# A change to a kernel

A Trainium2 kernel in raw Bass. Each change is traced through the code before it is run; then its result is given, and at the end why.

## The inputs

From the reference program:

~~~python
kernel_name = 'mk_sandwich_d2_jaxref_r8_7ec8b8'
~~~

The reference program's inputs, by name, type and shape:

~~~text
L0_attn_x: float32 [16, 256, 128]
L0_attn_in_proj_w: float32 [128, 512]
L0_attn_conv_w: float32 [256, 4]
L0_attn_conv_b: float32 [256]
L0_attn_x_proj_w: float32 [256, 40]
L0_attn_dt_proj_w: float32 [8, 256]
L0_attn_dt_proj_b: float32 [256]
L0_attn_A_log: float32 [256, 16]
L0_attn_D_param: float32 [256]
L0_attn_out_proj_w: float32 [256, 128]
L0_ffn_wq: float32 [128, 128]
L0_ffn_bq: float32 [128]
L0_ffn_wk: float32 [128, 128]
L0_ffn_bk: float32 [128]
L0_ffn_wv: float32 [128, 128]
L0_ffn_bv: float32 [128]
L0_ffn_wo: float32 [128, 128]
L0_ffn_bo: float32 [128]
L0_ffn_ln1_g: float32 [128]
L0_ffn_ln1_b: float32 [128]
L0_ffn_ln2_g: float32 [128]
L0_ffn_ln2_b: float32 [128]
L0_ffn_wr: float32 [128, 8]
L0_ffn_w1: float32 [8, 128, 512]
L0_ffn_b1: float32 [8, 512]
L0_ffn_w2: float32 [8, 512, 128]
L0_ffn_b2: float32 [8, 128]
L1_attn_W_qkv: float32 [128, 384]
L1_attn_b_qkv: float32 [384]
L1_attn_W_out: float32 [128, 128]
L1_attn_b_out: float32 [128]
L1_ffn_wqkv: float32 [2, 128, 1536]
L1_ffn_q_scale: float32 [2, 64]
L1_ffn_k_scale: float32 [2, 64]
L1_ffn_wo: float32 [2, 512, 128]
L1_ffn_ln_g: float32 [2, 128]
L1_ffn_ln_b: float32 [2, 128]
L1_ffn_w1: float32 [2, 128, 682]
L1_ffn_b1: float32 [2, 682]
L1_ffn_w2: float32 [2, 341, 128]
L1_ffn_b2: float32 [2, 128]
~~~

## The kernel

This version passes the check below. Parts that the changes do not touch are left out, as marked.

~~~python
from contextlib import ExitStack
import numpy as np
import concourse.bass as bass
from concourse import mybir
F32 = mybir.dt.float32
BF16 = mybir.dt.bfloat16
ALU = mybir.AluOpType
ACT = mybir.ActivationFunctionType
AX = mybir.AxisListType
P = 128
NB, T, C = 16, 256, 128
NTOK = NB * T
EPS = 1e-5
def at_least(eng, sem, value):
    if not isinstance(value, int) or value > 0:
        eng.wait_ge(sem, value)
class Steps:
    def __init__(self, eng, sem, per=0):
        self.eng, self.sem, self.per, self.n, self.base = eng, sem, per, 0, 0
# ... lines 20 to 36 left out
    def sem(self, name):
        self.sems.append(self.ctx.enter_context(self.nc.semaphore(f"{self.tag}_{name}")))
        return self.sems[-1]
# ... lines 40 to 49 left out
def layout_mamba(a):
    xp = a["L0_attn_x_proj_w"].reshape(2, P, 40).transpose(1, 0, 2)
    bc = xp[:, :, 8:40]
    sel = np.zeros((96, 32, P), np.float32)
    for k in range(96):
        sel[k, k % 32] = 1.0
    return {
# ... lines 57 to 59 left out
        "xp_w": np.ascontiguousarray(np.concatenate([bc, bc, bc, xp[:, :, 0:8]], axis=2)),
# ... lines 61 to 64 left out
        "sel": sel.astype(mybir.dt.np(BF16)),
        "sel8": np.ascontiguousarray(sel[:, 0:8, :]).astype(mybir.dt.np(BF16)),
# ... lines 67 to 153 left out
            f"qk_scale_{n}": rows(row).reshape(P, 2, 2, 64),
            f"w1p_{n}": w1.reshape(P, 6, P),
            f"w2p_{n}": np.ascontiguousarray(w2.reshape(3, P, C).transpose(1, 0, 2)),
            f"b1p_{n}": np.ascontiguousarray(b1.reshape(6, P).T),
            f"b2_row_{n}": rows(a["L1_ffn_b2"][n]),
            f"ln_g_col_{n}": columns(a["L1_ffn_ln_g"][n]),
            f"ln_b_col_{n}": columns(a["L1_ffn_ln_b"][n]),
        }
    return out
# ... lines 163 to 169 stand in the diff
        m = Arena(nc, ctx, "m")
        ident = m.sb("ident", [P, P])
        in_w = m.sb("in_w", [P, 512])
        convb = m.sb("convb", [P, 256, KC])
        conv_w = m.sb("conv_w", [P, KC, 256])
        conv_b = m.sb("conv_b", [P, H])
        xp_w = m.sb("xp_w", [P, H, 104])
        dt_w = m.sb("dt_w", [P, 256])
        dt_b = m.sb("dt_b", [P, H])
        a_neg = m.sb("a_neg", [P, H, NS])
        d_col = m.sb("d_col", [P, H])
        d_diag = m.sb("d_diag", [P, H, P])
        out_w = m.sb("out_w", [P, H, C])
        sel = m.sb("sel", [96, 32, P], BF16)
# ... lines 184 to 191 left out
        u = [m.sb(f"u{i}", [P, H, GT]) for i in range(2)]
        gz = [m.sb(f"gz{i}", [P, H, GT]) for i in range(2)]
        dt = [m.sb(f"dt{i}", [P, H, SQ, T]) for i in range(2)]
        dtu = [m.sb(f"dtu{i}", [P, H, GT]) for i in range(2)]
        bc = [m.sb(f"bc{i}", [96, GT], BF16) for i in range(2)]
        rest = m.sb("rest", [96, GT])
        mid = m.sb("mid", [96, GT], BF16)
        rest2 = m.sb("rest2", [96, GT])
        dtr = m.sb("dtr", [P, GT])
        e_abs = m.sb("e_abs", [P, H, GT])
        lnp = m.sb("lnp", [P, H, GT])
        da = [m.sb(f"da{i}", [P, H, SQ, T]) for i in range(4)]
        bsb = [m.sb(f"bsb{i}", [P, GT]) for i in range(4)]
        bu = [m.sb(f"bu{i}", [P, H, GT]) for i in range(4)]
        hs = [m.sb(f"hs{i}", [P, H, GT]) for i in range(2)]
        prod = [m.sb(f"prod{i}", [P, H, GT]) for i in range(2)]
        yg = m.sb("yg", [P, H, GT])
# ... lines 209 to 214 left out
        b_ps = [m.ps(f"b_ps{i}") for i in range(2)]
        c_ps = m.ps("c_ps")
        y_ps = [m.ps(f"y_ps{h}") for h in range(H)]
        pr = [m.ps(f"pr{i}") for i in range(2)]
        po = m.ps("po")
        w_in = m.sem("w_in")
        x_in = [m.sem(f"x_in{i}") for i in range(2)]
        x1_out = [m.sem(f"x1_out{i}") for i in range(2)]
        pre_step, post_step, act_step = m.sem("pre_step"), m.sem("post_step"), m.sem("act_step")
        w_ready, a_exp = m.sem("w_ready"), m.sem("a_exp")
        var_ready, rstd_ready, xn_ready = m.sem("var_ready"), m.sem("rstd_ready"), m.sem("xn_ready")
# ... lines 226 to 232 stand in the diff
        NW = 11
        with nc.Block() as block:
            @block.sync
            def _(sp):
                for dst, src in ((ident[:, :], w["ident"]), (in_w[:, :], w["L0_attn_in_proj_w"]),
                                 (convb[:, :, :].rearrange("p d k -> p (d k)"), w["conv_rep"]),
                                 (conv_b[:, :], w["conv_b_col"]),
                                 (xp_w[:, :, :], w["xp_w"]), (dt_w[96:104, :], w["L0_attn_dt_proj_w"]),
                                 (dt_b[:, :], w["dt_b_col"]), (a_neg[:, :, :], w["A_col"]),
                                 (d_col[:, :], w["D_col"]), (out_w[:, :, :], w["out_w"]),
                                 (sel[:, :, :], w["sel"])):
# ... lines 244 to 257 left out
                    sp.wait_ge(x1_out[p], 16 * NG // 2)
            @block.gpsimd
            def _(pool):
                pool.wait_ge(w_ready, 1)
                def pre_rstd(g):
                    pool.wait_ge(var_ready, g + 1)
                    nc.gpsimd.tensor_tensor(rstd[:, :], ve[:, :], mhalf[:, :], ALU.pow).then_inc(rstd_ready, 1)
                def post_rstd(g):
                    pool.wait_ge(ovar_ready, g + 1)
# ... lines 267 to 286 stand in the diff
                    body(2 * k + 2, 0)
                body(NG - 1, 1, last=True)
                post_rstd(NG - 1)
            @block.tensor
            def _(pe):
                pe.wait_ge(w_ready, 1)
                def transposes(g, p):
                    pe.wait_ge(xn_ready, g + 1)
                    at_least(pe, dt_rd, 2 * g - 1)
# ... lines 296 to 314 left out
                def project(g, p):
                    pe.wait_ge(u_sb, 4 * g + 3)
                    for h in range(H):
                        last = pe.matmul(pr[1][0:104, :], xp_w[:, h, :], u[p][:, h, :], start=(h == 0), stop=(h == 1))
                    last.then_inc(bc_mm, 1)
                def step_size(g, p, h):
                    if h == 0:
                        pe.wait_ge(u_sb, 4 * g + 4)
                        pe.wait_ge(bc_hi, 2 * g + 2)
                    else:
                        pe.wait_ge(rest_rd, g + 1)
# ... lines 326 to 336 stand in the diff
                    pe.matmul(c_ps[:, :], sel[:, NS + s, :], bc[p][:, :], start=True, stop=True).then_inc(cc_mm, 1)
                def add_state(g, p, s):
                    n = g * NS + s
                    pe.wait_ge(prod_rd, n + 1)
                    if s == 0:
                        at_least(pe, yg_rd, g)
                    for h in range(H):
                        last = pe.matmul(y_ps[h][:, :], ident[:, :], prod[s % 2][:, h, :], start=(s == 0), stop=False)
                    last.then_inc(y_acc, 1)
                def add_skip(g, p):
                    for h in range(H):
                        last = pe.matmul(y_ps[h][:, :], d_diag[:, h, :], u[p][:, h, :], start=False, stop=True)
                    last.then_inc(y_mm, 1)
                def out_proj(g):
                    pe.wait_ge(yg_rd, g + 1)
                    at_least(pe, on_rd, g)
                    for c in range(NCH):
                        for h in range(H):
                            last = pe.matmul(po[:, c * P:(c + 1) * P], yg[:, h, c * P:(c + 1) * P], out_w[:, h, :],
                                             start=(h == 0), stop=(h == 1))
# ... lines 357 to 367 stand in the diff
                            out_proj(g - 1)
                        if not last:
                            if s == 2:
                                transposes(g + 1, 1 - p)
                            if 3 <= s < 7:
                                inner(g + 1, 1 - p, (s - 3) // 2, range(KC // 2) if s % 2 else range(KC // 2, KC))
                            if s == 7:
                                inner(g + 1, 1 - p, 2)
                                inner(g + 1, 1 - p, 3)
                            if s == 8:
                                project(g + 1, 1 - p)
                            if s == 9:
                                step_size(g + 1, 1 - p, 0)
                                step_size(g + 1, 1 - p, 1)
                    add_state(g, p, NS - 1)
                    add_skip(g, p)
                transposes(0, 0)
                for j in range(4):
                    inner(0, 0, j)
# ... lines 387 to 394 stand in the diff
                    body(2 * k + 2, 0)
                for k in range(0, 1):
                    turns(k)
                with pe.Fori(1, NG // 2 - 1) as k:
                    turns(k)
                body(NG - 1, 1, last=True)
                out_proj(NG - 1)
            @block.scalar
            def _(act):
# ... lines 404 to 406 left out
                def copy_xT(g):
# ... lines 408 to 410 left out
                    nc.scalar.copy(xnT[:, :, KC - 1:], pool_view).then_inc(xT_sb, 1)
# ... lines 412 to 422 left out
                def bc_high(g, p):
                    act.wait_ge(bc_mm, g + 1)
                    at_least(act, cc_mm, NS * (g - 1))
                    nc.scalar.copy(bc[p][:, :], pr[1][0:96, :]).then_inc(bc_hi, 1)
                    at_least(act, dt_mm, 2 * g)
                    nc.scalar.copy(dtr[96:104, :], pr[1][96:104, :]).then_inc(bc_hi, 1)
                def softplus(g, p):
                    own.turn(g)
                    for h in range(H):
                        act.wait_ge(dt_mm, 2 * g + h + 1)
                        own.mark(nc.scalar.activation(e_abs[:, h, :], pr[h][:, :], ACT.Abs, bias=dt_b[:, h:h + 1]))
                    own.settle()
                    own.mark(nc.scalar.activation(e_abs[:, :, :], e_abs[:, :, :], ACT.Exp, scale=-1.0))
                    own.settle()
# ... lines 437 to 451 stand in the diff
                    for s in range(NS):
                        if s + B_AHEAD < NS:
                            b_copy(g, p, s + B_AHEAD)
                        elif not last:
                            b_copy(g + 1, 1 - p, s + B_AHEAD - NS)
                        for h in range(H):
                            if s + AHEAD < NS:
                                decay(g, p, s + AHEAD, h)
                            elif not last:
                                decay(g + 1, 1 - p, s + AHEAD - NS, h)
# ... lines 462 to 477 left out
                for s in range(B_AHEAD):
                    b_copy(0, 0, s)
                for s in range(AHEAD):
                    for h in range(H):
# ... lines 482 to 488 left out
            def _(dve):
# ... lines 490 to 493 left out
                for i in range(4):
                    dve.memset(da[i][:, :, :, 0:1], 0.0)
# ... lines 496 to 499 left out
                for h in range(H):
# ... lines 501 to 503 left out
                def pre_stats(g, p, n):
                    pre_own.turn(g)
                    dve.wait_ge(x_in[p], n)
                    for c in range(NCH):
                        pre_own.mark(dve.bn_stats(stat[:, c, :], xt[:, g, c, :]))
                    pre_own.settle(apart=True)
                    for c in range(NCH):
                        pre_own.mark(dve.bn_aggr(mv[:, c, :], stat[:, c, :]))
                    pre_own.settle()
                    dve.tensor_scalar(ve[:, :], mv[:, :, 1], EPS, None, ALU.add).then_inc(var_ready, 1)
                def pre_norm(g, p):
                    dve.wait_ge(rstd_ready, g + 1)
                    at_least(dve, xT_ps, g)
                    for c in range(NCH):
                        last = dve.tensor_scalar(xn[:, c, :], xt[:, g, c, :], mv[:, c, 0:1], rstd[:, c:c + 1],
                                                 ALU.subtract, ALU.mult)
                    last.then_inc(xn_ready, 1)
                def split(g, p):
                    dve.wait_ge(bc_hi, 2 * g + 2)
                    dve.tensor_tensor(rest[:, :], pr[1][0:96, :], bc[p][:, :], ALU.subtract).then_inc(rest_rd, 1)
                    dve.wait_ge(rest_rd, g + 1)
                    pre_own.mark(dve.tensor_copy(bc[p][32:64, :], rest[32:64, :]))
                    pre_own.mark(dve.tensor_copy(mid[64:96, :], rest[64:96, :]))
                    pre_own.settle()
                    pre_own.mark(dve.tensor_tensor(rest2[64:96, :], rest[64:96, :], mid[64:96, :], ALU.subtract))
                    pre_own.settle()
                    dve.tensor_copy(bc[p][64:96, :], rest2[64:96, :]).then_inc(bc_rd, 1)
                def step_size(g, p, h):
                    dve.wait_ge(ln_sb, g + 1)
                    flat = dt[p][:, h, :, :].rearrange("p q t -> p (q t)")
                    if h == 0:
                        at_least(dve, da_rd, 2 * NS * (g - 1))
                    pre_own.mark(dve.tensor_scalar(flat, pr[h][:, :], dt_b[:, h:h + 1], 0.0, ALU.add, ALU.max))
                    pre_own.settle()
# ... lines 538 to 558 stand in the diff
                def gate(g, p):
                    dve.wait_ge(y_mm, g + 1)
                    at_least(dve, out_mm, g)
                    dve.tensor_tensor(yg[:, 0, :], y_ps[0][:, :], gz[p][:, 0, :], ALU.mult)
                    dve.tensor_tensor(yg[:, 1, :], y_ps[1][:, :], gz[p][:, 1, :], ALU.mult).then_inc(yg_rd, 1)
                def post_stats(g):
                    post_own.turn(g)
                    dve.wait_ge(out_mm, g + 1)
                    for c in range(NCH):
# ... lines 568 to 571 left out
                    post_own.settle()
                    dve.tensor_scalar(ove[:, :], omv[:, :, 1], EPS, None, ALU.add).then_inc(ovar_ready, 1)
                def post_add(g, p, n):
                    dve.wait_ge(orstd_ready, g + 1)
                    for c in range(NCH):
                        ins = dve.tensor_scalar(on[:, c, :], po[:, c * P:(c + 1) * P], omv[:, c, 0:1],
                                                orstd[:, c:c + 1], ALU.subtract, ALU.mult)
                    post_own.mark(ins)
                    post_own.settle()
# ... lines 581 to 615 stand in the diff
                    body(2 * k + 2, 0)
                for k in range(0, 1):
                    turns(k)
                with dve.Fori(1, NG // 2 - 1) as k:
                    turns(k)
                body(NG - 1, 1, last=True)
                gate(NG - 1, 1)
                post_stats(NG - 1)
                post_add(NG - 1, 1, 16 * (NG // 2 - 1))
        m.clear_semaphores()
def phase_attention(nc, w, x1_dram, xa_dram, h2T_dram, logit_dram):
    NH, HD, G, J, HP = 16, 8, 4, 4, 32
    NCH = T // P
    PIECES, LEAD = 4, 6
    MBANK = (1, 1, 1, 0)
    with ExitStack() as ctx:
# ... lines 632 to 638 left out
        g1, b1, g2, b2 = (m.sb(n, [P, 1]) for n in ("g1", "b1", "g2", "b2"))
# ... lines 640 to 648 left out
        v = [m.sb(f"v{i}", [P, NCH, NH, HP]) for i in range(2)]
# ... lines 650 to 652 left out
        rsum = m.sb("rsum", [P, NCH, NH])
        o = m.sb("o", [P, NCH, NH, HD])
# ... lines 655 to 684 left out
        with nc.Block() as block:
            @block.sync
            def _(sp):
# ... lines 688 to 690 left out
                loads = ((ident, "ident"), (wq, "wq_pad"), (wk, "wk_pad"), (bq, "bq_pad"), (bk, "bk_pad"),
                         (wv, "L0_ffn_wv"), (wo, "L0_ffn_wo"), (bv, "bv_row"), (bo, "bo_row"), (wr, "L0_ffn_wr"),
                         (g1, "ln1_g_col"), (b1, "ln1_b_col"), (g2, "ln2_g_col"), (b2, "ln2_b_col"))
# ... lines 694 to 731 left out
            def _(pe):
# ... lines 733 to 842 left out
                def body(b, p, first=False, last=0):
                    q = 1 - p
                    for t in range(8):
                        def between():
                            if t > 0:
                                weigh(b, p, t - 1)
                            elif not first:
# ... lines 850 to 852 left out
                        elif last < 2:
# ... lines 854 to 886 left out
                        if t == 6:
                            if not first:
                                if last < 1:
                                    pe.wait_ge(hT_sb, b + 3)
                                elif last < 2:
# ... lines 892 to 933 left out
            def _(act):
# ... lines 935 to 949 left out
                def heads_out(b):
                    act.wait_ge(pv_mm, 8 * (b + 1))
                    at_least(act, oq_mm, b)
                    for h in range(2):
                        nc.scalar.copy(oT[:, 2 * h:2 * h + 2, :], o_ps[:, 2 * h:2 * h + 2, :]).then_inc(oT_sb, 1)
                def out_copy(b):
                    act.wait_ge(o2_mm, b + 1)
                    at_least(act, wo_mm, b)
                    nc.scalar.copy(oT2[:, :], flat[0][:, 0:T]).then_inc(o2_sb, 1)
                def h2_affine(b, p, stored):
# ... lines 960 to 962 left out
                    nc.scalar.activation(h2T[p][:, :], flat[1][:, 0:T], ACT.Identity, bias=b2[:, 0:1],
# ... lines 964 to 998 left out
            def _(dve):
# ... lines 1000 to 1006 left out
                s = float(HD) ** -0.5
# ... lines 1008 to 1010 left out
                for i in range(2):
                    ins = dve.memset(v[i][:, :, :, HD:HD + 1], 1.0)
# ... lines 1013 to 1041 left out
                def k_bias(b, p):
                    dve.wait_ge(k_mm, b + 1)
                    at_least(dve, s2_mm, 8 * (b - 1))
                    dve.tensor_tensor(kT[p][:, :, :], ms[:, :, :], bk[:, :].unsqueeze(2).to_broadcast([P, G, T]), ALU.add).then_inc(k_sb, 1)
                def v_bias(b, p):
                    dve.wait_ge(v_mm, b + 1)
                    at_least(dve, pv_mm, 8 * (b - 1))
                    src = flat[0][:, 0:T].rearrange("p (c h d) -> p c h d", c=NCH, h=NH)
                    for c in range(NCH):
                        ins = dve.tensor_tensor(v[p][:, c, :, 0:HD], src[:, c, :, :],
                                                bv[:, :].rearrange("p (h d) -> p h d", h=NH), ALU.add)
                    ins.then_inc(v_sb, 1)
                def row_max(b, t):
# ... lines 1055 to 1057 left out
                    dst = mpad[:, c, g, :].rearrange("p (j r) -> p j r", r=HP)[:, :, HD]
# ... lines 1059 to 1062 left out
                def normalise(b):
# ... lines 1064 to 1066 left out
                    for c in range(NCH):
                        src = flat[c].rearrange("p (h r) -> p h r", r=HP)
                        out.mark(dve.reciprocal(rsum[:, c, :], src[:, :, HD]))
                    out.settle()
                    for c in range(NCH):
                        src = flat[c].rearrange("p (h r) -> p h r", r=HP)
                        ins = dve.tensor_tensor(o[:, c, :, :], src[:, :, 0:HD],
                                                rsum[:, c, :].unsqueeze(2).to_broadcast([P, NH, HD]), ALU.mult)
                    ins.then_inc(o_rd, 1)
                def residual(b, p, stored):
# ... lines 1077 to 1079 left out
                    out.mark(dve.tensor_tensor(ob[:, :, :], src, bo[:, :].unsqueeze(1).to_broadcast([P, NCH, C]), ALU.add))
# ... lines 1081 to 1102 left out
                def body(b, p, first=False, last=0):
                    q = 1 - p
                    for t in range(8):
# ... lines 1106 to 1134 left out
                        elif last < 2:
# ... lines 1136 to 1169 left out
def phase_experts(nc, w, x1_dram, xa_dram, h2T_dram, logit_dram, x2_dram):
    NE, FD, NF, CAP = 8, 512, 4, NTOK // 4
    NG, GT, NCH = 8, 512, 4
# ... lines 1173 to 1175 left out
    hv = h2T_dram.rearrange("p (g t) -> g p t", t=GT)
    with ExitStack() as ctx:
# ... lines 1178 to 1186 left out
        b2 = m.sb("b2", [NE, C])
        sel = m.sb("sel", [96, NE, P], BF16)
# ... lines 1189 to 1199 left out
        rest, mid, rest2 = m.sb("rest", [96, GT]), m.sb("mid", [96, GT], BF16), m.sb("rest2", [96, GT])
        hg = [m.sb(f"hg{i}", [P, GT]) for i in range(2)]
        xg = [m.sb(f"xg{i}", [P, NCH, C]) for i in range(2)]
        ag = [m.sb(f"ag{i}", [P, NCH, C]) for i in range(2)]
        hr = [m.sb(f"hr{i}", [P, NF, GT]) for i in range(2)]
        gb = [m.sb(f"gb{i}", [P, GT]) for i in range(2)]
        yw = m.sb("yw", [P, GT])
        acc = [m.sb(f"acc{i}", [P, GT]) for i in range(2)]
# ... lines 1208 to 1225 left out
        with nc.Block() as block:
            @block.sync
            def _(sp):
                sp.dma_start(lg[:, :, :], logit_dram).then_inc(l_in, 16)
                for dst, name in ((ident, "ident"), (upto, "upto"), (ones, "ones"), (order, "order"),
                                  (fresh, "fresh"), (w1, "w1"), (w2, "w2"), (b1, "b1"), (b2, "L0_ffn_b2"), (sel, "sel8")):
# ... lines 1232 to 1254 left out
            def _(pe):
# ... lines 1256 to 1278 left out
                def gates(g, e):
                    n = g * NE + e
                    at_least(pe, gb_sb, n)
                    pe.matmul(gb_ps[:, :], sel[:, e, :], gs[:, bass.ds(g * GT, GT)], start=True, stop=True).then_inc(gb_mm, 1)
# ... lines 1283 to 1293 left out
                def bias(g):
                    at_least(pe, r_rd, g - 1)
                    pe.matmul(ms[:, :], b2[:, :], gT[:, bass.ds(g * GT, GT)], start=True, stop=True).then_inc(b2_mm, 1)
# ... lines 1297 to 1301 left out
                def body(g, p, first=False):
                    for e in range(NE):
# ... lines 1304 to 1306 left out
                        for f in range(NF):
# ... lines 1308 to 1310 left out
                            elif not first:
# ... lines 1312 to 1324 left out
            def _(act):
                act.wait_ge(top_d, 1)
                nc.scalar.activation(pb[:, :, :], lg2[:, :, :], ACT.Exp).then_inc(pb_e, 1)
                for g in range(NG):
                    act.wait_ge(gT_mm, g + 1)
                    nc.scalar.copy(gs[:, g * GT:(g + 1) * GT], h_ps[g % 2][0:96, :]).then_inc(gT_sb, 1)
                    nc.scalar.copy(gT[:, g * GT:(g + 1) * GT], h_ps[g % 2][0:NE, :]).then_inc(gT_cp, 1)
# ... lines 1332 to 1337 left out
                def gate_copy(g, e):
# ... lines 1339 to 1341 left out
                    nc.scalar.copy(gb[e % 2][:, :], gb_ps[:, :]).then_inc(gb_sb, 1)
# ... lines 1343 to 1351 left out
            def _(dve):
# ... lines 1353 to 1356 left out
                def wide(a):
                    return a.unsqueeze(2).to_broadcast([P, NC, NE])
# ... lines 1359 to 1368 left out
                def choose(src, k):
                    do(dve.tensor_reduce(top[:, :], src[:, :, :], AX.X, ALU.max))
                    do(dve.tensor_tensor(val[:, :, :], src[:, :, :], wide(top[:, :]), ALU.is_equal))
                    do(dve.tensor_tensor(val[:, :, :], val[:, :, :], order[:, :].unsqueeze(1).to_broadcast([P, NC, NE]), ALU.mult))
# ... lines 1373 to 1387 left out
                do(dve.tensor_tensor(tot[:, 1, :, :], tot[:, 1, :, :],
                                     run[:, 0, :, NC - 1:NC].to_broadcast([P, NE, NC]), ALU.add))
# ... lines 1390 to 1403 left out
                for g in range(NG):
                    cols = slice(g * GT, (g + 1) * GT)
# ... lines 1406 to 1455 left out
                def body(g, p, first=False):
                    for e in range(NE):
# ... lines 1458 to 1460 left out
                        elif not first:
# ... lines 1462 to 1481 left out
WTOK = HOP * (NWIN - 1) + WIN
def phase_windows(nc, w, x2_dram, x3_dram, r_dram):
    NT, TAIL, HD = 18, WTOK - P, 8
    NG, SQ, NCH = NB // 2, 2, 4
# ... lines 1486 to 1488 left out
    with ExitStack() as ctx:
# ... lines 1490 to 1504 left out
        on, oT = m.sb("on", [P, SQ * NWIN, WIN]), m.sb("oT", [P, 4, SQ * NWIN, HD])
# ... lines 1506 to 1531 left out
        with nc.Block() as block:
# ... lines 1533 to 1655 left out
            def _(act):
                def copy_x(k):
                    for i, tiles in enumerate(banks(k)):
                        act.wait_ge(xT_mm, 2 * k + i + 1)
                        if tiles[0] >= NB:
                            ins = nc.scalar.copy(xT[:, :, P:WTOK], t_ps[i][:, 0:2 * P].rearrange("p (b t) -> p b t", t=TAIL))
                        else:
                            ins = nc.scalar.copy(xT[:, tiles[0]:tiles[-1] + 1, 0:P],
# ... lines 1664 to 1686 left out
            def _(dve):
# ... lines 1688 to 1691 left out
                scale = float(HD) ** -0.5
# ... lines 1693 to 1710 left out
                def bias(b):
                    dve.wait_ge(qk_mm, b + 1)
                    dve.tensor_tensor(qk[:, b, :, :], s_ps[b % 4][:, :].rearrange("p (i n) -> p i n", i=2),
                                      bqk[:, :].unsqueeze(1).to_broadcast([P, 2, 2 * C]), ALU.add).then_inc(qk_sb, 1)
                def shift(g):
                    dve.wait_ge(s_mm, g + 1)
                    at_least(dve, ex_rd, g)
                    dve.tensor_tensor(sc[:, :, :].rearrange("p (i j) t -> p i (j t)", i=4), s_all[:, :, 0:P],
                                      off[:, :].unsqueeze(1).to_broadcast([P, 4, P]), ALU.add).then_inc(sc_rd, 1)
# ... lines 1720 to 1722 left out
                    dve.tensor_tensor(sc[:, :, :], sc[:, :, :], nb[:, :].unsqueeze(2).to_broadcast([P, 4 * SQ * 2, WIN]),
# ... lines 1724 to 1732 left out
                def divide(g):
# ... lines 1734 to 1736 left out
                    dve.tensor_tensor(on[:, :, :], o_ps[:, :].rearrange("p (k t) -> p k t", t=WIN),
                                      ri[:, :, :, :].rearrange("p s i l -> p (s i l)").unsqueeze(2).to_broadcast([P, SQ * NWIN, WIN]),
# ... lines 1739 to 1754 left out
                def take(g):
                    dve.wait_ge(y_mm, g + 1)
                    at_least(dve, yn_rd, g)
                    dve.tensor_tensor(y[:, :, :], y_ps[:, :].rearrange("p (c n) -> p c n", c=NCH),
                                      bo[:, :].unsqueeze(1).to_broadcast([P, NCH, C]), ALU.add).then_inc(y_rd, 1)
# ... lines 1760 to 1796 left out
def phase_local_attention(nc, w, layer, r_dram, out_dram):
    NH, HD, NP, NCH = 8, 64, 4, 2
    INNER = NH * HD
# ... lines 1800 to 1803 left out
    with ExitStack() as ctx:
# ... lines 1805 to 1809 left out
        tab = m.sb("tab", [P, NCH, 2, 2, HD])
        scale_row = m.sb("scale_row", [P, 2, 2, HD])
        mhalf = m.sb("mhalf", [P, 2 * NH])
        rt = [m.sb(f"rt{i}", [P, NCH, C]) for i in range(4)]
        hT = m.sb("hT", [P, T + 1])
        sq = m.sb("sq", [P, 2, NH, HD])
        ss, rinv = m.sb("ss", [P, 2 * NH]), m.sb("rinv", [P, 2 * NH])
        qs = [m.sb(f"qs{i}", [P, NCH, NH]) for i in range(2)]
        c1, c2, c3 = (m.sb(n, [P, 2, NH, HD]) for n in ("c1", "c2", "c3"))
        kn = m.sb("kn", [P, NH, HD])
# ... lines 1820 to 1837 left out
        rink_rd = m.sem("rink_rd")
        rT_mm, hT_sb, qk_mm, sq_rd, ss_rd, rinv_rd, qs_rd = (m.sem(n) for n in ("rT_mm", "hT_sb", "qk_mm", "sq_rd", "ss_rd", "rinv_rd", "qs_rd"))
        c12_rd, c3_rd, kn_rd, qkT_mm, qkT_sb, v_mm, v_sb = (m.sem(n) for n in ("c12_rd", "c3_rd", "kn_rd", "qkT_mm", "qkT_sb", "v_mm", "v_sb"))
# ... lines 1841 to 1843 left out
        with nc.Block() as block:
# ... lines 1845 to 1858 left out
                with sp.Fori(0, NB // 4 - 1) as k:
                    for i in range(4):
                        turn(4 * k + i, i, i % 2)
                for i in range(4):
                    turn(NB - 4 + i, i, i % 2, more=False)
                for p in range(2):
                    sp.wait_ge(r_out[p], 16 * NB // 2)
            @block.gpsimd
            def _(pool):
# ... lines 1868 to 1877 stand in the diff
                with pool.Fori(1, NB) as b:
                    for c in range(NCH):
                        rotate(b, c)
            @block.tensor
            def _(pe):
                pe.wait_ge(w_rd, 1)
                def transpose_r(b, i, after_v):
                    pe.wait_ge(r_in[i], 4 * (b - i) + 16)
                    at_least(pe, v_sb, after_v)
# ... lines 1887 to 1900 left out
                def transpose_qk(b, c):
                    n = NCH * b + c
                    pe.wait_ge(kn_rd, n + 1)
                    for j in range(NP):
                        pe.transpose(qk_ps[:, 0, j * P:(j + 1) * P],
                                     c3[:, 0, 2 * j:2 * j + 2, :].rearrange("p h d -> p (h d)"), ident[:, :])
                    for j in range(NP):
                        last = pe.transpose(qk_ps[:, 1, j * P:(j + 1) * P],
                                            kn[:, 2 * j:2 * j + 2, :].rearrange("p h d -> p (h d)"), ident[:, :])
                    last.then_inc(qkT_mm, 1)
                def scores(b, p, u):
# ... lines 1912 to 1916 left out
                    k0 = 0 if c == 0 else P - HD
# ... lines 1918 to 1934 left out
                def weigh(b, p, u):
# ... lines 1936 to 1942 left out
                    for h in range(2):
                        dst = o_ps[h * HD:(h + 1) * HD, j * P:(j + 1) * P]
                        cols = slice((2 * j + h) * HD, (2 * j + h + 1) * HD)
# ... lines 1946 to 1955 left out
                def lagged(b, p, u, lag, first, do):
                    if u >= lag:
                        do(b, p, u - lag)
                    elif not first:
                        do(b - 1, 1 - p, u - lag + U)
                def body(b, p, i, first=False, last=0):
                    for u in range(U):
# ... lines 1963 to 1985 left out
                        if u == 7:
                            if last == 0:
                                pe.wait_ge(hT_sb, 2 * (b + 3))
                            elif last == 1:
# ... lines 1990 to 2018 left out
            def _(act):
                def shift(b):
                    act.wait_ge(rT_mm, b + 1)
                    at_least(act, v_mm, NCH * b)
                    nc.scalar.copy(hT[0:HD, 0:T], a_ps[0:HD, 0:T]).then_inc(hT_sb, 1)
                    nc.scalar.copy(hT[HD:P, 1:T + 1], a_ps[HD:P, 0:T]).then_inc(hT_sb, 1)
                def square(b, c):
                    n = NCH * b + c
                    act.wait_ge(c12_rd, n + 1)
# ... lines 2028 to 2030 left out
                def v_copy(b, p, c):
# ... lines 2032 to 2035 left out
                    nc.scalar.copy(v[p][:, c, :], a_ps[:, :]).then_inc(v_sb, 1)
                def qk_copy(b, p, c):
                    n = NCH * b + c
                    act.wait_ge(qkT_mm, n + 1)
# ... lines 2040 to 2042 left out
                    for h in range(2):
                        rows_ = slice(h * HD, (h + 1) * HD)
                        nc.scalar.copy(kT[p][rows_, h, :, cols],
                                       qk_ps[rows_, 1, :].rearrange("p (j t) -> p j t", j=NP)).then_inc(qkT_sb, 1)
                    nc.scalar.copy(qT[p][:, :, cols], qk_ps[:, 0, :].rearrange("p (j t) -> p j t", j=NP)).then_inc(qkT_sb, 1)
# ... lines 2048 to 2058 left out
                def p_copy(b, u):
# ... lines 2060 to 2064 left out
                    nc.scalar.copy(pT[u % 2][:, 0:k, :], t_ps[u % 2][:, 0:k * P].rearrange("p (h t) -> p h t", h=k)).then_inc(pT_sb, 1)
                def o_copy(b, c):
# ... lines 2067 to 2069 left out
                    nc.scalar.copy(oT[c][:, :, :], o_ps[:, :].rearrange("p (j t) -> p j t", j=NP)).then_inc(oT_sb, 1)
                def body(b, p, first=False, last=0):
                    q = 1 - p
                    for u in range(U):
                        if u >= 2:
                            p_copy(b, u - 2)
                        elif not first:
# ... lines 2077 to 2113 left out
            def _(dve):
# ... lines 2115 to 2117 left out
                for i in range(2):
                    dve.memset(kT[i][:, :, :, :], 0.0)
                    dve.memset(pn[i][:, :, 0:HD], 0.0)
# ... lines 2121 to 2124 left out
                dve.wait_ge(w_rd, 1)
                def rotary(b, c):
                    n = NCH * b + c
                    dve.wait_ge(qk_mm, n + 1)
                    at_least(dve, c3_rd, n)
                    x = qk_ps[:, :, :].rearrange("p i (h d) -> p i h d", h=NH)
                    def table(i, d0, d1):
                        return tab[:, c, :, i, d0:d1].unsqueeze(2).to_broadcast([P, 2, NH, d1 - d0])
                    hf = HD // 2
# ... lines 2134 to 2151 stand in the diff
                    at_least(dve, rinv_rd, n)
                    dve.tensor_reduce(ss[:, :], sq[:, :, :, :].rearrange("p i h d -> p (i h) d"), AX.X, ALU.add).then_inc(ss_s, 1)
                    dve.wait_ge(ss_s, n + 1)
                    dve.tensor_scalar(ss[:, :], ss[:, :], 1e-24, None, ALU.max).then_inc(ss_rd, 1)
                def q_scale(b, p, c):
                    n = NCH * b + c
                    dve.wait_ge(rinv_rd, n + 1)
                    if c == 0:
                        at_least(dve, ex_rd, 2 * U * (b - 1))
                    dve.tensor_scalar(qs[p][:, c, :], rinv[:, 0:NH], 8.0, None, ALU.mult).then_inc(qs_rd, 1)
# ... lines 2162 to 2192 left out
                def body(b, p, i, first=False, last=0):
                    q = 1 - p
                    for u in range(U):
                        maxima(b, p, u)
                        if u > 0:
                            divide(b, u - 1)
                        elif not first:
                            divide(b - 1, U - 1)
                        if u == 0 and not first:
                            residual(b - 1, q, (i - 1) % 4, 0)
                        if u == 3 and not first:
                            residual(b - 1, q, (i - 1) % 4, 1)
# ... lines 2205 to 2221 stand in the diff
                def turns(k):
                    for i in range(4):
                        body(4 * k + 2 + i, i % 2, (i + 2) % 4)
                for k in range(0, 1):
                    turns(k)
                with dve.Fori(1, NB // 4 - 1) as k:
                    turns(k)
                body(NB - 2, 0, 2, last=1)
                body(NB - 1, 1, 3, last=2)
# ... lines 2231 to 2234 left out
def phase_local_ffn(nc, w, layer, r_dram, out_dram, x_dram=None):
    NG, NCH, GT, NF = 8, 4, 512, 3
# ... lines 2237 to 2241 left out
    with ExitStack() as ctx:
# ... lines 2243 to 2245 left out
        b1, b2 = m.sb("b1", [P, 2 * NF]), m.sb("b2", [P, C])
# ... lines 2247 to 2253 left out
        hT = [m.sb(f"hT{i}", [P, GT]) for i in range(2)]
        gl = [m.sb(f"gl{i}", [P, NF, GT]) for i in range(2)]
        hid = [m.sb(f"hid{i}", [P, NF, GT]) for i in range(2)]
# ... lines 2257 to 2271 left out
        with nc.Block() as block:
            @block.sync
            def _(sp):
# ... lines 2275 to 2280 left out
                for dst, src in ((ident, w["ident"]), (down, w["down"]), (carry, w["carry"]), (w1, wv_("w1p")),
                                 (w2, wv_("w2p")), (b1, wv_("b1p")), (b2, wv_("b2_row")), (lg, wv_("ln_g_col")),
# ... lines 2283 to 2364 left out
            def _(act):
                act.wait_ge(w_rd, 1)
                def gather(g, p):
                    act.wait_ge(sh_mm, g + 1)
                    at_least(act, hn_rd, g)
                    nc.scalar.copy(h[:, :, HC:], sh_ps[:, 0:NCH * HC].rearrange("p (c n) -> p c n", c=NCH)).then_inc(h_rd, 1)
                    nc.scalar.copy(h[:, :, 0:HC], rt[:, g, :, 0:HC]).then_inc(h_rd, 1)
# ... lines 2372 to 2397 left out
            def _(dve):
# ... lines 2399 to 2424 left out
                def finish(g, p):
                    end.turn(g)
                    dve.wait_ge(o_mm, g + 1)
                    dve.tensor_tensor(ob[:, :, :], o_ps[:, :].rearrange("p (c n) -> p c n", c=NCH),
                                      b2[:, :].unsqueeze(1).to_broadcast([P, NCH, C]), ALU.add).then_inc(ob_rd, 1)
# ... lines 2430 to 2501 left out
~~~

## The check

Each version is built for the chip and then run in the instruction-level simulator with its race detector on. The run must end, and the outputs must be finite and agree with the reference within bounds. A version can fail by a data race, a semaphore race, a deadlock, NaN or inf, wrong values, a read of memory that it has not written, or a refusal by the build. The simulator fills memory that was never written with NaN and refuses most reads of bytes that still belong to an earlier tile.

## Change 1, to the kernel above

~~~diff
--- before.py
+++ after.py
@@ -163,7 +163,7 @@
 def phase_mamba(nc, w, x_dram, x1_dram):
     NG, GT, NCH, SQ = 8, 512, 4, 2
     NS, H, KC = 16, 2, 4
-    AHEAD, B_AHEAD = 2, 3
+    AHEAD, B_AHEAD = 2, 2
     xv = x_dram.rearrange("(g c p) n -> g p c n", c=NCH, p=P)
     ov = x1_dram.rearrange("(g c p) n -> g p c n", c=NCH, p=P)
     with ExitStack() as ctx:
@@ -226,7 +226,8 @@
         xT_ps, xT_sb, u_mm, u_sb = m.sem("xT_ps"), m.sem("xT_sb"), m.sem("u_mm"), m.sem("u_sb")
         bc_mm, bc_hi, rest_rd, bc_rd = m.sem("bc_mm"), m.sem("bc_hi"), m.sem("rest_rd"), m.sem("bc_rd")
         dt_mm, ln_sb, dt_rd, dtu_rd = m.sem("dt_mm"), m.sem("ln_sb"), m.sem("dt_rd"), m.sem("dtu_rd")
-        bb_mm, cc_mm, b_sb, da_rd = m.sem("bb_mm"), m.sem("cc_mm"), m.sem("b_sb"), m.sem("da_rd")
+        be_mm, bo_mm, cc_mm, b_sb, da_rd = m.sem("be_mm"), m.sem("bo_mm"), m.sem("cc_mm"), m.sem("b_sb"), m.sem("da_rd")
+        bue_rd = m.sem("bue_rd")
         bu_rd, scanned, prod_rd, y_acc = m.sem("bu_rd"), m.sem("scanned"), m.sem("prod_rd"), m.sem("y_acc")
         y_mm, yg_rd, out_mm = m.sem("y_mm"), m.sem("yg_rd"), m.sem("out_mm")
         ovar_ready, orstd_ready, on_rd = m.sem("ovar_ready"), m.sem("orstd_ready"), m.sem("on_rd")
@@ -267,20 +268,23 @@
                     nc.gpsimd.tensor_tensor(orstd[:, :], ove[:, :], mhalf[:, :], ALU.pow).then_inc(orstd_ready, 1)
                 def step(g, p, s):
                     n = g * NS + s
-                    if s == 0:
+                    if s == 1:
                         pool.wait_ge(dtu_rd, g + 1)
-                    pool.wait_ge(b_sb, n + 1)
-                    at_least(pool, scanned, 2 * n - 6)
-                    b2 = bsb[s % 4][:, :].unsqueeze(1).to_broadcast([P, H, GT])
+                    pool.wait_ge(b_sb, (NS // 2) * g + s // 2 + 1)
+                    at_least(pool, scanned, n - 1)
+                    b2 = bsb[s // 2 % 4][:, :].unsqueeze(1).to_broadcast([P, H, GT])
                     nc.gpsimd.tensor_tensor(bu[s % 4][:, :, :], dtu[p][:, :, :], b2, ALU.mult).then_inc(bu_rd, 1)
                 def body(g, p, first=False, last=False):
-                    for s in range(NS):
+                    for s in range(3, NS, 2):
                         step(g, p, s)
-                        if s == 1 and not last:
+                        if s == 3 and not last:
                             pre_rstd(g + 1)
-                        if s == 5 and not first:
+                        if s == 7 and not first:
                             post_rstd(g - 1)
+                    if not last:
+                        step(g + 1, 1 - p, 1)
                 pre_rstd(0)
+                step(0, 0, 1)
                 body(0, 0, first=True)
                 with pool.Fori(0, NG // 2 - 1) as k:
                     body(2 * k + 1, 1)
@@ -326,11 +330,15 @@
                     pe.matmul(pr[h][:, :], dt_w[96:104, h * P:(h + 1) * P], dtr[96:104, :],
                               start=True, stop=True).then_inc(dt_mm, 1)
                 def b_row(g, p, s):
-                    n = g * NS + s
+                    i = (NS // 2) * g + s // 2
                     if s == 0:
                         pe.wait_ge(bc_rd, g + 1)
-                    at_least(pe, b_sb, n - 1)
-                    pe.matmul(b_ps[s % 2][:, :], sel[:, s, :], bc[p][:, :], start=True, stop=True).then_inc(bb_mm, 1)
+                    if s % 2 == 0:
+                        at_least(pe, bue_rd, i)
+                        pe.matmul(b_ps[0][:, :], sel[:, s, :], bc[p][:, :], start=True, stop=True).then_inc(be_mm, 1)
+                    else:
+                        at_least(pe, b_sb, i)
+                        pe.matmul(b_ps[1][:, :], sel[:, s, :], bc[p][:, :], start=True, stop=True).then_inc(bo_mm, 1)
                 def c_row(g, p, s):
                     n = g * NS + s
                     at_least(pe, prod_rd, n)
@@ -357,11 +365,11 @@
                     last.then_inc(out_mm, 1)
                 def body(g, p, first=False, last=False):
                     for s in range(NS):
+                        c_row(g, p, s)
                         if s + B_AHEAD + 1 < NS:
                             b_row(g, p, s + B_AHEAD + 1)
                         elif not last:
                             b_row(g + 1, 1 - p, s + B_AHEAD + 1 - NS)
-                        c_row(g, p, s)
                         if s > 0:
                             add_state(g, p, s - 1)
                         if s == 3 and not first:
@@ -387,8 +395,9 @@
                 project(0, 0)
                 step_size(0, 0, 0)
                 step_size(0, 0, 1)
-                for s in range(B_AHEAD + 1):
+                for s in range(2):
                     b_row(0, 0, s)
+                b_row(0, 0, 2)
                 body(0, 0, first=True)
                 def turns(k):
                     body(2 * k + 1, 1)
@@ -437,15 +446,16 @@
                     at_least(act, dt_rd, 2 * g)
                     nc.scalar.activation(lnp[:, :, :], e_abs[:, :, :], ACT.Ln, bias=1.0).then_inc(ln_sb, 1)
                 def b_copy(g, p, s):
-                    n = g * NS + s
-                    act.wait_ge(bb_mm, n + 1)
-                    at_least(act, bu_rd, n - 3)
-                    nc.scalar.copy(bsb[s % 4][:, :], b_ps[s % 2][:, :]).then_inc(b_sb, 1)
+                    if s % 2 == 1:
+                        i = (NS // 2) * g + s // 2
+                        act.wait_ge(bo_mm, i + 1)
+                        at_least(act, bu_rd, i - 3)
+                        nc.scalar.copy(bsb[s // 2 % 4][:, :], b_ps[1][:, :]).then_inc(b_sb, 1)
                 def decay(g, p, s, h):
                     n = g * NS + s
                     if s == 0:
                         act.wait_ge(dt_rd, 2 * g + h + 1)
-                    at_least(act, scanned, 2 * n + h - 7)
+                    at_least(act, scanned, n - 3)
                     nc.scalar.activation(da[s % 4][:, h, :, 1:], dt[p][:, h, :, 1:], ACT.Exp,
                                          scale=a_neg[:, h, s:s + 1]).then_inc(da_rd, 1)
                 def body(g, p, first=False, last=False):
@@ -538,21 +548,31 @@
                     dve.tensor_tensor(flat, flat, lnp[:, h, :], ALU.add).then_inc(dt_rd, 1)
                     if h == 1:
                         dve.wait_ge(dt_rd, 2 * g + 2)
-                        at_least(dve, bu_rd, NS * (g - 1))
+                        at_least(dve, bu_rd, NS // 2 * (g - 1))
                         dve.tensor_tensor(dtu[p][:, :, :], dt[p][:, :, :, :].rearrange("p h q t -> p h (q t)"),
                                           u[p][:, :, :], ALU.mult).then_inc(dtu_rd, 1)
-                def scan(g, p, s, h):
+                def drive(g, p, s):
                     n = g * NS + s
-                    dve.wait_ge(da_rd, 2 * n + h + 1)
-                    if h == 0:
-                        dve.wait_ge(bu_rd, n + 1)
-                        at_least(dve, prod_rd, n - 1)
-                    dve.tensor_tensor_scan(hs[s % 2][:, h, :], da[s % 4][:, h, :, :].rearrange("p q t -> p (q t)"),
-                                           bu[s % 4][:, h, :], 0.0, ALU.mult, ALU.add).then_inc(scanned, 1)
+                    i = (NS // 2) * g + s // 2
+                    dve.wait_ge(be_mm, i + 1)
+                    if s == 0:
+                        dve.wait_ge(dtu_rd, g + 1)
+                    at_least(dve, scanned, n - 3)
+                    b2 = b_ps[0][:, :].unsqueeze(1).to_broadcast([P, H, GT])
+                    dve.tensor_tensor(bu[s % 4][:, :, :], dtu[p][:, :, :], b2, ALU.mult).then_inc(bue_rd, 1)
+                def scan(g, p, s):
+                    n = g * NS + s
+                    i = (NS // 2) * g + s // 2
+                    dve.wait_ge(da_rd, 2 * n + 2)
+                    dve.wait_ge(bu_rd if s % 2 else bue_rd, i + 1)
+                    at_least(dve, prod_rd, n - 1)
+                    dve.tensor_tensor_scan(hs[s % 2][:, :, :].rearrange("p h t -> p (h t)"),
+                                           da[s % 4][:, :, :, :].rearrange("p h q t -> p (h q t)"),
+                                           bu[s % 4][:, :, :].rearrange("p h t -> p (h t)"), 0.0, ALU.mult, ALU.add).then_inc(scanned, 1)
                 def times_c(g, p, s):
                     n = g * NS + s
                     dve.wait_ge(cc_mm, n + 1)
-                    dve.wait_ge(scanned, 2 * n + 2)
+                    dve.wait_ge(scanned, n + 1)
                     at_least(dve, y_acc, n - 1)
                     c2 = c_ps[:, :].unsqueeze(1).to_broadcast([P, H, GT])
                     dve.tensor_tensor(prod[s % 2][:, :, :], hs[s % 2][:, :, :], c2, ALU.mult).then_inc(prod_rd, 1)
@@ -581,35 +601,38 @@
                     at_least(dve, x1_out[p], n)
                     dve.tensor_tensor(xo[p][:, :, :], on[:, :, :], xt[:, g, :, :], ALU.add).then_inc(on_rd, 1)
                 def body(g, p, first=False, last=False):
-                    for s in range(NS):
-                        scan(g, p, s, 0)
-                        scan(g, p, s, 1)
-                        if s > 0:
-                            times_c(g, p, s - 1)
+                    for k in range(NS // 2):
+                        if not last:
+                            if k == 0:
+                                pre_stats(g + 1, 1 - p, 8 * (g + 1 - (1 - p)) + 16)
+                            if k == 1:
+                                pre_norm(g + 1, 1 - p)
+                            if k == 5:
+                                split(g + 1, 1 - p)
+                            if k == 6:
+                                step_size(g + 1, 1 - p, 0)
+                                step_size(g + 1, 1 - p, 1)
                         if not first:
-                            if s == 1:
+                            if k == 1:
                                 gate(g - 1, 1 - p)
-                            if s == 4:
+                            if k == 3:
                                 post_stats(g - 1)
-                            if s == 5:
+                            if k == 4:
                                 post_add(g - 1, 1 - p, 8 * (g - 1 - (1 - p)))
-                        if not last:
-                            if s == 0:
-                                pre_stats(g + 1, 1 - p, 8 * (g + 1 - (1 - p)) + 16)
-                            if s == 1:
-                                pre_norm(g + 1, 1 - p)
-                            if s == 9:
-                                split(g + 1, 1 - p)
-                            if s == 11:
-                                step_size(g + 1, 1 - p, 0)
-                            if s == 12:
-                                step_size(g + 1, 1 - p, 1)
-                    times_c(g, p, NS - 1)
+                        scan(g, p, 2 * k)
+                        scan(g, p, 2 * k + 1)
+                        times_c(g, p, 2 * k)
+                        if 2 * k + 2 < NS:
+                            drive(g, p, 2 * k + 2)
+                        elif not last:
+                            drive(g + 1, 1 - p, 0)
+                        times_c(g, p, 2 * k + 1)
                 pre_stats(0, 0, 16)
                 pre_norm(0, 0)
                 split(0, 0)
                 step_size(0, 0, 0)
                 step_size(0, 0, 1)
+                drive(0, 0, 0)
                 body(0, 0, first=True)
                 def turns(k):
                     body(2 * k + 1, 1)
@@ -1868,10 +1891,16 @@
                 pool.wait_ge(w_rd, 1)
                 def rotate(b, c):
                     n = NCH * b + c
+                    pool.wait_ge(c12_rd, n + 1)
+                    at_least(pool, qkT_mm, n)
+                    nc.gpsimd.tensor_tensor(c3[:, :, :, :], c1[:, :, :, :], c2[:, :, :, :], ALU.add).then_inc(c3_rd, 1)
                     pool.wait_ge(ss_rd, n + 1)
                     at_least(pool, qs_rd, n)
-                    at_least(pool, kn_rd, n)
                     nc.gpsimd.tensor_tensor(rinv[:, NH:], ss[:, NH:], mhalf[:, NH:], ALU.pow).then_inc(rink_rd, 1)
+                    pool.wait_ge(c3_rd, n + 1)
+                    pool.wait_ge(rink_rd, n + 1)
+                    nc.gpsimd.tensor_tensor(kn[:, :, :], c3[:, 1, :, :], rinv[:, NH:].unsqueeze(2).to_broadcast([P, NH, HD]),
+                                            ALU.mult).then_inc(kn_rd, 1)
                     nc.gpsimd.tensor_tensor(rinv[:, :NH], ss[:, :NH], mhalf[:, :NH], ALU.pow).then_inc(rinv_rd, 1)
                 for c in range(NCH):
                     rotate(0, c)
@@ -2134,18 +2163,6 @@
                     dve.tensor_tensor(c1[:, :, :, :], x, table(0, 0, HD), ALU.mult)
                     dve.tensor_tensor(c2[:, :, :, 0:hf], x[:, :, :, hf:HD], table(1, 0, hf), ALU.mult)
                     dve.tensor_tensor(c2[:, :, :, hf:HD], x[:, :, :, 0:hf], table(1, hf, HD), ALU.mult).then_inc(c12_rd, 1)
-                def join(b, c):
-                    n = NCH * b + c
-                    dve.wait_ge(c12_rd, n + 1)
-                    at_least(dve, kn_rd, n)
-                    at_least(dve, qkT_mm, n)
-                    dve.tensor_tensor(c3[:, :, :, :], c1[:, :, :, :], c2[:, :, :, :], ALU.add).then_inc(c3_rd, 1)
-                def k_norm(b, c):
-                    n = NCH * b + c
-                    dve.wait_ge(c3_rd, n + 1)
-                    dve.wait_ge(rink_rd, n + 1)
-                    dve.tensor_tensor(kn[:, :, :], c3[:, 1, :, :], rinv[:, NH:].unsqueeze(2).to_broadcast([P, NH, HD]),
-                                      ALU.mult).then_inc(kn_rd, 1)
                 def square_sums(b, c):
                     n = NCH * b + c
                     dve.wait_ge(sq_rd, n + 1)
@@ -2205,17 +2222,12 @@
                         if u in (0, 4) and last < 2:
                             rotary(b + 1, u // 4)
                         if u in (1, 5) and last < 2:
-                            join(b + 1, u // 4)
                             square_sums(b + 1, u // 4)
-                        if u in (2, 6) and last < 2:
-                            k_norm(b + 1, u // 4)
                         if u in (3, 7) and last < 2:
                             q_scale(b + 1, q, u // 4)
                 for c in range(NCH):
                     rotary(0, c)
-                    join(0, c)
                     square_sums(0, c)
-                    k_norm(0, c)
                     q_scale(0, 0, c)
                 body(0, 0, 0, first=True)
                 body(1, 1, 1)
~~~

### Trace

1. The diff, hunk by hunk.
- `B_AHEAD` goes from 3 to 2.
- `bb_mm` becomes `be_mm` and `bo_mm`; `bue_rd` is new.
- Pool `step` runs odd s only, with slot `bsb[s // 2 % 4]` and `scanned` counted once per step. `pre_rstd` moves to s=3 and `post_rstd` to s=7.
- PE `b_row` sends even rows to `b_ps[0]` and odd rows to `b_ps[1]`. `c_row` is issued ahead of `b_row`. The prologue issues rows 0, 1, 2.
- ACT `b_copy` copies odd rows only, and `decay` waits `scanned >= n - 3`.
- DVE gains `drive` (even `bu`, read straight from `b_ps[0]`), one scan over both h, a `times_c` wait of `n + 1`, and a body in pairs.
- In local attention, c3 and kn move from DVE to Pool; `join` and `k_norm` go.

2. Does one scan over 1024 elements leak h=0 into h=1? `dve.memset(da[i][:, :, :, 0:1], 0.0)` zeroes column 0 of every (h, q) row, and `decay` writes only `1:`. At elements 0, 256, 512 and 768 the multiplier is therefore 0, so the state restarts at `bu`. All three views are contiguous, and `wait_ge(da_rd, 2 * n + 2)` covers both halves. No leak.

3. Slots of `bu`. DVE writes slots 0 and 2, Pool writes 1 and 3. `drive` at n needs scan n-4 finished, which is count n-3: `at_least(dve, scanned, n - 3)`. Pool waits n-1, which is stricter. Step 3 asks for 2, met by scans 0 and 1; step (g+1, 1) asks for 16(g+1), which is every scan of group g. `decay` reuses `da[s % 4]` under the same n-3. The units agree.

4. Odd row path. Row s has i = 8g + s//2. PE waits `b_sb >= i`, so the preceding odd copy has left `b_ps[1]`. ACT waits `bo_mm >= i + 1` and `bu_rd >= i - 3`, so Pool has finished with index i-4, the last user of that one of the four slots. Pool waits `b_sb >= i + 1`. Eight odd rows per group keep i mod 4 equal to s//2 mod 4. For s=1, g=0: i=0, slot 0, `b_sb` 1. For s=15, g=7: i=63, slot 3, `b_sb` 64. Closed.

5. Even row path. PE waits `bue_rd >= i` before overwriting `b_ps[0]`, and `drive` waits `be_mm >= i + 1`. Only PE and DVE touch that bank, and they alternate. The Trainium skill's PSUM page says VectorE may take one tensor input from PSUM; the other input, `dtu`, is in SBUF. GpSimd reads `bsb`, never PSUM.

6. Deadlock in the steady state? PE at s=2k-1 issues `c_row(2k-1)` (needs `times_c(2k-2)`), then `b_row(2k+2)`, which waits `drive(2k)`. DVE issues `drive(2k)` right after `times_c(2k-2)` and before `times_c(2k-1)`; its own row 2k was sent at PE s=2k-3. PE at s=2k issues `b_row(2k+3)`, needing the copy of row 2k+1, which ACT makes at s=2k-1. `times_c(2k+1)` wants `y_acc >= 2k`, from `add_state(2k-1)` at PE s=2k, before `c_row(2k+1)`. `times_c(2k)` comes after scan 2k+1, whose decay ACT issued at s=2k-1; the old order put it after that scan too. No cycle.

7. Prologue and turn of group. Row 2 waits `bue_rd >= 1`, from `drive(0, 0, 0)`, which needs row 0 and `dtu_rd` 1; both precede it. Row 3 at PE s=0 waits `b_sb >= 1`; ACT's `range(B_AHEAD)` copies row 1. At s=15 of group g, PE waits `drive(g+1, 0)`. DVE reaches that after `times_c(14)`, with `step_size` already run at k=6 and row 0 sent at PE s=13. At the last group both `last` guards skip it.

8. Interleaved tasks. `pre_norm` at k=1 waits Pool's `pre_rstd` after step 3; step 3 needs scans 0 and 1 (k=0) and row 3, copied by ACT at s=1. PE transposes follow at s=2. `split` at k=5 comes after `times_c(9)`, whose `c_row(9)` PE issues before its `step_size(…, 1)` wait on `rest_rd`; row 12 waits on `drive(10)`, which is in k=4. With scans 0 to 9 done, ACT may run to s=11, where the old waits also stopped it. `step_size` at k=6 leaves ACT free to s=13, also as before. ACT's positions for these tasks are in lines left out, so only this equality can be shown. `post_stats` at k=3 needs `out_proj` at PE s=3; `post_add` at k=4 needs Pool after step 7. Both are reachable.

9. Reuse of `dtu[p]`. `step_size` waits `bu_rd >= 8(g - 1)`, all Pool readers of group g-2. DVE's own drives of that group were awaited by its scans through `bue_rd`. `bc[p]` is rewritten after `cc_mm >= 16(g - 1)`; PE issues every b_row of group g-2 before its last c_row, and the skill's TensorE page has matmuls finishing in program order. `hs` is held by `prod_rd >= n - 1`; the latest scan, 2k+1, needs `times_c(2k-1)`, already issued. Ordered.

10. Local attention on Pool. c3 waits `c12_rd >= n + 1` and `qkT_mm >= n`. The latter means PE has read the old c3 and kn; PE waited on `kn_rd`, so Pool's previous kn read of c3 and rinv is also over, which replaces the dropped `kn_rd` wait. kn waits `c3_rd` and `rink_rd` explicitly, which the skill's GPSIMD page makes safest between Pool instructions. Operands are SBUF. `rotary` still waits `c3_rd >= n` before c1 and c2. `ss` is rewritten after `rinv_rd >= n`, which follows both pows. Writers are unique: `c3_rd` and `kn_rd` are now incremented by Pool alone.

11. Does moving them block DVE? `q_scale` waits `rinv_rd >= n + 1`, behind c3(n), hence behind PE's transpose n-1. Formerly `join` waited the same `qkT_mm` one or two slots earlier, so DVE now stops later, never earlier. PE reaches transpose n-1 from kn alone, without DVE. The prologue runs c=0 then c=1 in the same way.

12. Weighing. No printed line leaves an access unordered, mixes units of `scanned`, or closes a cycle. The remaining risk is a hidden line still counting `scanned` or `bu_rd` in old units, which nothing printed shows. The riskiest new access is `drive` reading `b_ps[0]` while PE refills it; `at_least(pe, bue_rd, i)` closes it. The forecast is a pass.

Verdict before the run: it passes the check (chance of passing: 86 in 100).

### Result

The version passed the check. It also gave the right result on a Trainium2 chip.

## Why change 1 passed

A near version deadlocked:

~~~text
DeadlockException: Deadlock detected!
simulate(): machine quiescent with 35 timeline(s) still parked — deadlock:
  core 0 I-138: parked on SemWait { wait: SyncWait { sync_type: semaphore, id: 128, ant_name: Some("m_b_sb"), wait_mode: sem_ge_imm, wait_value: Some(2), wait_reg: None }, receive_overhead_ns: 8 }
  core 0 I-1440: parked on SemWait { wait: SyncWait { sync_type: semaphore, id: 126, ant_name: Some("m_bo_mm"), wait_mode: sem_ge_imm, wait_value: Some(2), wait_reg: None }, receive_overhead_ns: 8 }
[cut]
~~~

From that version to this one:

~~~diff
--- before.py
+++ after.py
@@ -164,5 +164,5 @@
     NG, GT, NCH, SQ = 8, 512, 4, 2
     NS, H, KC = 16, 2, 4
-    AHEAD, B_AHEAD = 2, 3
+    AHEAD, B_AHEAD = 2, 2
     xv = x_dram.rearrange("(g c p) n -> g p c n", c=NCH, p=P)
     ov = x1_dram.rearrange("(g c p) n -> g p c n", c=NCH, p=P)
~~~

The lookahead had to keep matching the PE prologue. That prologue is now spelled out: `for s in range(2):` issues rows 0 and 1, then `b_row(0, 0, 2)`. The body issues row `s + B_AHEAD + 1`, so its first trip sends row 3 only because `AHEAD, B_AHEAD = 2, 2`. All rows 0, 1, 2, 3 and on are sent, with no gap.

The near version differs in that one constant. With 3, the first trip sends row 4 and row 3 is never sent. ACT's first trip reaches `b_copy(0, 0, 3)`, where i is 1, and waits `bo_mm >= 2`; row 1 is the only odd row issued so far. Row 5, at PE s=1, would raise `bo_mm` but first waits `at_least(pe, b_sb, i)` with i = 2, which needs the copy of row 3. The message shows both awaited values: `m_bo_mm` at 2 and `m_b_sb` at 2. The `m_bo_mm` wait is ACT's copy. The `m_b_sb` wait is likely Pool's step 3 or PE's row 5, since both ask for 2.

The rule comes from the code: the rows issued before the loop must number `B_AHEAD + 1`, which the old `range(B_AHEAD + 1)` tied to the constant. The message confirms the circular wait.

The trace in hindsight. Step 7 decided it: rows 0 to 2 come first and "Row 3 at PE s=0 waits `b_sb >= 1`", so the row sequence has no gap. It did not say that the literal prologue fits only `B_AHEAD` 2.

Two steps contain a false detail. Step 8: "`step_size` at k=6 leaves ACT free to s=13, also as before" holds for h=0 only; the old h=1 call followed scan 12, so the old decay waits let ACT reach s=14. Step 11: "one or two slots earlier" is two in the body: `join` at u=1 and 5, `q_scale` at 3 and 7. Its "from kn alone, without DVE" also overstates: kn(n-1) needs DVE's `c12_rd` and `ss_rd` for n-1, which DVE raises before that `q_scale`.

Step 8 rested on ACT lines left out; the pass settles that doubt and step 12's doubt about hidden old counts, in the simulator and for the chip run.

To carry over. When a change replaces a prologue loop bounded by a lookahead constant with literal calls, list the indices that the prologue and the first loop trip issue, and check that none is skipped.
